# A change to a kernel

A Trainium2 kernel in raw Bass. Each change is traced through the code before it is run; then its result is given, and at the end why.

## The inputs

From the reference program:

~~~python
kernel_name = 'mk_vit_tower_cls_d2_tok_img768_r4_384d76'
~~~

The reference program's inputs, by name, type and shape:

~~~text
x: float32 [4, 3, 512, 192]
cls_tok: float32 [1, 1, 192]
L0_tok_freq_bands: float32 [6]
L0_tok_W: float32 [192, 6912]
L0_attn_norm1_w: float32 [192]
L0_attn_w_in: float32 [192, 780]
L0_attn_conv_w: float32 [384, 4]
L0_attn_w_bc: float32 [384, 96]
L0_attn_D_skip: float32 [6]
L0_attn_w_out: float32 [384, 192]
L0_attn_norm2_w: float32 [192]
L0_attn_ff_w1: float32 [192, 768]
L0_attn_ff_b1: float32 [768]
L0_attn_ff_w2: float32 [768, 192]
L0_attn_ff_b2: float32 [192]
L0_ffn_ln1_g: float32 [192]
L0_ffn_ln1_b: float32 [192]
L0_ffn_in_proj_w: float32 [576, 192]
L0_ffn_in_proj_b: float32 [576]
L0_ffn_out_proj_w: float32 [192, 192]
L0_ffn_out_proj_b: float32 [192]
L0_ffn_ln2_g: float32 [192]
L0_ffn_ln2_b: float32 [192]
L0_ffn_router_w: float32 [8, 192]
L0_ffn_router_b: float32 [8]
L0_ffn_w1: float32 [8, 192, 768]
L0_ffn_b1: float32 [8, 768]
L0_ffn_w2: float32 [8, 768, 192]
L0_ffn_b2: float32 [8, 192]
L1_attn_W: float32 [4, 192, 192]
L1_attn_b: float32 [4, 192]
L1_attn_bn_gamma: float32 [4, 192]
L1_attn_bn_beta: float32 [4, 192]
L1_attn_bn_mean: float32 [4, 192]
L1_attn_bn_var: float32 [4, 192]
L1_ffn_gumbel_weights: float32 [3]
L1_ffn_n1l_g: float32 [192]
L1_ffn_n1l_b: float32 [192]
L1_ffn_n1s_g: float32 [192]
L1_ffn_n1s_b: float32 [192]
L1_ffn_w_qkv: float32 [192, 576]
L1_ffn_w_proj: float32 [192, 192]
L1_ffn_b_proj: float32 [192]
L1_ffn_n2l_g: float32 [192]
L1_ffn_n2l_b: float32 [192]
L1_ffn_n2s_g: float32 [192]
L1_ffn_n2s_b: float32 [192]
L1_ffn_w_fc1: float32 [192, 768]
L1_ffn_b_fc1: float32 [768]
L1_ffn_w_fc2: float32 [768, 192]
L1_ffn_b_fc2: float32 [192]
~~~

## The kernel

This version passes the check below. Parts that the changes do not touch are left out, as marked.

~~~python
from contextlib import ExitStack
import numpy as np
import concourse.bass as bass
from concourse import mybir
ALU = mybir.AluOpType
ACT = mybir.ActivationFunctionType
F32 = mybir.dt.float32
F16 = mybir.dt.float16
I32 = mybir.dt.int32
X = mybir.AxisListType.X
BATCH, SEQ, D = 4, 512, 192
T = SEQ + 1
NT = BATCH * T
TT = 114
NTILE = NT // TT
CW = 3 * TT
NCH = NT // CW
DH = D // 2
NW = SEQ * 3 * D * BATCH // (BATCH * SEQ)
NB2 = 12
HEADS, HD = 12, 16
FF = 4 * D
NF = FF // 128
EXPERTS = 8
DIN, SH, ST, SP = 384, 6, 8, 64
L = 57
NC1 = T // L
NBC = NT // L
LANES = NBC * SH // 2
KT = [(k * TT, min(TT, T - k * TT)) for k in range((T + TT - 1) // TT)]
W_SCALE = 64.0
MAGIC = 12582912.0
TWO_PI = 6.283185
HALF_PI = 1.5707963
CONST = {}
def _constants():
# ... lines 37 to 43 stand in the diff
    parts.append(("swap", swap))
    parts.append(("h48", (p // 8)[:, None] == np.arange(SH)[None]))
    for z in range(2):
        parts.append((f"sel{z}", ((p % SH)[:, None] == (q // 16)[None]) & (((q // 8) % 2) == z)[None]))
    parts.append(("bc", (p // SH)[:, None] == np.arange(NBC // 2)[None]))
    parts.append(("kv", (p // HD)[:, None] == (q // HD)[None]))
    parts.append(("rank", np.broadcast_to(EXPERTS - np.arange(EXPERTS), (128, EXPERTS))))
    at, cols = 0, []
    for name, a in parts:
        CONST[name] = (at, a.shape[1])
        at += a.shape[1]
        cols.append(np.asarray(a, np.float32))
    return np.ascontiguousarray(np.concatenate(cols, 1))
CONSTANTS = _constants()
class Own:
    def __init__(self, eng, sem):
        self.eng, self.sem, self.n = eng, sem, 0
    def did(self, ins):
        self.n += 1
        ins.then_inc(self.sem, 1)
        return ins
    def wait(self, but=0):
        if self.n > but:
            self.eng.wait_ge(self.sem, self.n - but)
class Core:
    def __init__(self, nc, ins):
        self.nc, self.ins, self.sems = nc, ins, []
        self.stored = nc.alloc_semaphore("out_stored")
        self.pair = [nc.alloc_psum_tensor(f"banks{2 * i}{2 * i + 1}", [128, 1024], F32) for i in range(4)]
        self.bank = [self.pair[i // 2][:, i % 2 * 512:(i % 2 + 1) * 512] for i in range(8)]
    def sem(self, name):
        self.sems.append(self.nc.alloc_semaphore(name))
        return self.sems[-1]
    def layer_end(self):
        self.nc.all_engine_barrier()
        self.nc.clear_and_free_semaphores(self.sems)
        self.nc.all_engine_barrier()
        self.sems = []
    def sb(self, ctx, name, shape, dt=F32):
        return ctx.enter_context(self.nc.sbuf_tensor(name, shape, dt))
    def const(self, name, rows=128):
        at, n = CONST[name]
        return self.consts[0:rows, at:at + n]
def bc(ap, shape):
    return ap.broadcast_to(shape)
def load_shared(c, out_ctx):
    nc = c.nc
    c.consts = c.sb(out_ctx, "consts", [128, CONSTANTS.shape[1]])
    c.ones = c.sb(out_ctx, "ones", [128, 512])
    c.hN = c.sb(out_ctx, "hN", [128, NTILE, D])
    loaded, ones_set = c.sem("consts_loaded"), c.sem("ones_set")
    with nc.Block() as block:
        @block.sync
        def _(sp):
            sp.dma_start(c.consts[:, :], c.ins["consts"]).then_inc(loaded, 16)
            sp.wait_ge(loaded, 16)
        @block.vector
        def _(dve):
            dve.memset(c.ones[:, :], 1.0).then_inc(ones_set, 1)
            dve.wait_ge(ones_set, 1)
def layer_buffers(c, ctx):
    c.xN = c.sb(ctx, "xN", [128, NTILE, D])
    c.xT = c.sb(ctx, "xT", [128, 2, NT])
    ones_row = c.sem("ones_row")
    with c.nc.Block() as block:
        @block.vector
        def _(dve):
            dve.memset(c.xT[DH:DH + 1, :, :], 1.0).then_inc(ones_row, 1)
def tok_features(c):
    nc = c.nc
    NCC = 5
    REST = NW % 128
    CC = [(k * 128, min(128, NW - k * 128)) for k in range(NCC)]
    HALF = NT // 2
    with ExitStack() as ctx:
        wT = c.sb(ctx, "tok_wT", [128, 2, NCC, NB2, D], F16)
        rT = c.sb(ctx, "raw_T", [128, NCC, NT])
        freq = c.sb(ctx, "freq", [128, 9])
        with ExitStack() as early:
            w = c.sb(early, "tok_w", [DH, 2, NW * NB2])
# ... lines 124 to 128 left out
            for i in range(BATCH):
                for k, (c0, n) in enumerate(CC):
                    jobs.append(("raw", i, k, n))
            for k, (c0, n) in enumerate(CC):
                for f in range(0, NB2, 2):
                    jobs.append(("w", k, f, n))
# ... lines 135 to 139 left out
            with nc.Block() as block:
                @block.sync
                def _(sp):
                    for b in range(BATCH):
# ... lines 144 to 155 left out
                def _(pe):
                    pe.wait_ge(raw_in, 16 * BATCH)
                    idn = c.const("ident")
                    for n, (kind, a, k, m) in enumerate(jobs):
# ... lines 160 to 170 left out
                        else:
                            if n == BATCH * NCC:
                                pe.wait_ge(w_in, 32)
                            c0 = CC[a][0]
                            for f in range(2):
                                for o in range(2):
                                    s = c0 * NB2 + k + f
                                    src = w[:, o, s:s + (m - 1) * NB2 + 1:NB2]
                                    idw = c.const("ident", DH)[:, 0:DH]
# ... lines 180 to 188 left out
                def _(dve):
                    for b in range(BATCH):
# ... lines 191 to 205 left out
                def _(act):
                    for n, (kind, b, k, m) in enumerate(jobs):
# ... lines 208 to 210 left out
                        act.copy(rT[:, k, b * T + 1:(b + 1) * T], c.bank[n % 8][:, :]).then_inc(ev[1], 1)
# ... lines 212 to 222 left out
        steps = [(hf, k, f, wf) for hf in range(2)
                 for k, f, wf in [(k, f, f) for k in range(NCC - 1) for f in range(6)]
                 + [(NCC - 1, 6 + p, 2 * p) for p in range(3)]]
        per = len(steps) // 2
        with nc.Block() as block:
# ... lines 228 to 233 left out
            def _(dve):
# ... lines 235 to 241 left out
                for n, (hf, k, f, wf) in enumerate(steps):
# ... lines 243 to 258 left out
                low_part(dve, len(steps) - 1, 1)
                write_h(1)
            @block.scalar
            def _(act):
                def high_parts(n):
# ... lines 264 to 267 left out
                    act.copy(fh[:, s, :, 0, :], feat[:, s, :, :]).then_inc(fhigh, 1)
                for n in range(len(steps)):
# ... lines 270 to 279 left out
            def _(pool):
                for n in range(len(steps)):
                    low_part(pool, n, 0)
            @block.tensor
            def _(pe):
                for n, (hf, k, f, wf) in enumerate(steps):
# ... lines 286 to 289 left out
                    for z, y in ((0, 0), (0, 1), (1, 0)):
                        for q in range(2):
                            if z:
                                pe.wait_ge(flow[q], n + 1)
                            for t in range(9):
                                ins = pe.matmul(c.bank[t // 2][0:TT, (t % 2) * D:(t % 2 + 1) * D],
                                                fh[:, s, q, z, t * TT:(t + 1) * TT], wT[:, y, k, 6 * q + wf, :],
                                                start=(n % per == 0 and q == z == y == 0 and t % 2 == 0),
                                                stop=(n % per == per - 1 and q == z == 1), skip_group_check=True)
# ... lines 299 to 303 left out
            def _(sp):
                sp.wait_ge(out_v, 18)
                for b in range(BATCH):
                    t, r = divmod(b * T, TT)
                    sp.dma_start(c.hN[r:r + 1, t, :], c.ins["cls_tok"][0]).then_inc(cls_in, 16)
                sp.wait_ge(cls_in, 16 * BATCH)
# ... lines 310 to 323 left out
def norm(c, name, outer, kind, gains, biases=None, residual=False, split=None):
    nc = c.nc
    with ExitStack() as ctx:
# ... lines 327 to 333 left out
        own_s, gb_in = c.sem(name + "_v_own"), c.sem(name + "_gains_in")
# ... lines 335 to 340 left out
        both = bool(outer and kind)
# ... lines 342 to 351 left out
        with nc.Block() as block:
# ... lines 353 to 362 left out
            def copy_out(eng, par):
                if n_dma:
                    eng.wait_ge(gb_in, 16 * n_dma)
                for n in range(2 * NCH):
# ... lines 367 to 390 left out
                    if split and par == 1:
                        eng.wait_ge(ev[0], ch + 1)
                        eng.wait_ge(ev[1], ch + 1)
                        cols = slice(ch * CW, (ch + 1) * CW)
                        eng.copy(split.h[:, 0:2, cols], split.x[:, :, cols]).then_inc(high, 1)
            def low_part(eng, ch, o):
                eng.wait_ge(high, ch + 1)
                cols, r = slice(ch * CW, (ch + 1) * CW), (128, 64)[o]
# ... lines 399 to 406 left out
            def _(dve):
                own = Own(dve, own_s)
# ... lines 409 to 474 left out
            def _(pe):
                for n in range(2 * NCH):
# ... lines 477 to 480 left out
                    for i in range(3):
                        for p0, c0, k in spans[o]:
                            ps = c.bank[n % 8][p0:p0 + k, i * TT:(i + 1) * TT]
                            y, idn = src[0:TT, 3 * ch + i, c0:c0 + k], c.const("ident", TT)[:, 0:TT]
                            ins = pe.matmul(ps, y, idn, start=True, stop=True) if p0 else pe.transpose(ps, y, idn)
                    ins.then_inc(tp, 1)
def mixer(c):
    with ExitStack() as ctx:
# ... lines 489 to 499 left out
        acT = c.sb(ctx, "C_start_T", [96, NT])
        place = [c.xT[:, o, :].bitcast(F16) for o in range(2)]
        half = Halves()
        half.b = place[0][0:112, 0:NT]
        half.ch = place[0][0:112, NT:2 * NT]
        half.cl = place[1][0:48, 0:NT]
        half.spare = place[1][0:48, NT:2 * NT]
        half.wh = c.sb(ctx, "B_end_high", [128, NBC * 96], F16)
        half.wl = c.sb(ctx, "B_end_low", [L, NBC * 96], F16)
        with ExitStack() as inner:
            mixer_bc(c, inner, raw, gs, ab, zx, acT, half)
        with ExitStack() as inner:
            mixer_chain(c, inner, sg, vT, gs, acT, half, de)
# ... lines 513 to 516 left out
def to_tokens(c, name, loads, terms, row, into=None, spike=None):
# ... lines 518 to 554 left out
def mixer_project(c, sg, vT, coef):
    nc = c.nc
    PROJ = 2 * DIN + 2 * SH
    S3 = T // 3
    with ExitStack() as ctx:
        vpad = c.sb(ctx, "v_padded", [128, 3, BATCH, T + 3])
# ... lines 561 to 567 left out
        pad0, own_s, conv = c.sem("v_pad_zeroed"), c.sem("mixp_v_own"), c.sem("convolved")
        pdone, pcopy, a1, a2 = c.sem("params_done"), c.sem("params_copied"), c.sem("params_act"), c.sem("params_max")
        qs, qt, silu = c.sem("lane_ready"), c.sem("lane_transposed"), c.sem("u_done")
        jobs = [(g, m, b, s) for m in range(3) for b in range(BATCH) for s in range(3) for g in (1, 0)]
        with nc.Block() as block:
# ... lines 573 to 578 left out
            def _(pe):
                pe.wait_ge(w_in, 16)
                for i in range(NBC):
                    for o in range(2):
                        ins = pe.matmul(c.bank[7][0:L, i * 2 * SH:(i + 1) * 2 * SH],
                                        c.xT[0:DH, o, i * L:(i + 1) * L], w[:, o, 2 * DIN:PROJ],
                                        start=(o == 0), stop=(o == 1))
                ins.then_inc(pdone, 1)
                for n, (g, m, b, s) in enumerate(jobs):
                    if n >= 6:
                        pe.wait_ge(ev[n % 2], (n - 6) // 2 + 1)
                    for o in range(2):
                        ins = pe.matmul(c.bank[n % 6][:, 0:S3], w[:, o, g * DIN + m * 128:g * DIN + (m + 1) * 128],
# ... lines 592 to 594 left out
                    if n == len(jobs) // 2:
                        pe.wait_ge(qs, 1)
                        for q in range(3):
                            for g2 in range(2):
                                at = (q * 2 + g2) * L
                                ins = pe.transpose(c.bank[6][0:LANES, at:at + L],
                                                   q3[0:L, q, g2 * LANES:(g2 + 1) * LANES],
                                                   c.const("ident", L)[:, 0:L])
                        ins.then_inc(qt, 1)
            @block.scalar
            def _(act):
# ... lines 606 to 610 left out
                def silu_u(i):
                    m, b = divmod(i, BATCH)
# ... lines 613 to 624 left out
            def _(dve):
                own = Own(dve, own_s)
# ... lines 627 to 633 left out
                def convolve(m, b):
                    o = vT[:, m, b * T:(b + 1) * T]
                    dve.wait_ge(ev[0], 3 * (m * BATCH + b + 1))
# ... lines 637 to 675 left out
def mixer_responses(c, ctx, coef, gs, ab, zx, de, vT, raw):
# ... lines 677 to 684 left out
    own_s, masked = c.sem("scan_steps"), c.sem("lane_masked_ready")
# ... lines 686 to 692 left out
    per = [min(5, NBC - 5 * i) for i in range(8)]
    def bc_range(i):
        return slice(i * 480, i * 480 + per[i] * 96)
    def bc_after(n):
        return n // 3 if n % 3 == 2 and n // 3 < 8 else None
    with nc.Block() as block:
# ... lines 699 to 702 left out
        def _(dve):
            own = Own(dve, own_s)
# ... lines 705 to 733 left out
            for q in range(2):
                vals = [zb[0:P, q, 0:1], g[0:P, q, L - 1, 1:2], g[0:P, q, L - 1, 0:1], zb[0:P, q, 1:2]]
                for j, v in enumerate(vals):
                    dve.tensor_scalar(r[0:P, q, j, :], c.const("bc", P), v, None, ALU.mult).then_inc(masked, 1)
# ... lines 738 to 744 left out
        def _(act):
            for n, (q, t0) in enumerate(jobs):
                k = min(4, L - t0)
                act.wait_ge(tp, n + 1)
                act.copy(gs[0:L, t0:t0 + k, q * P:(q + 1) * P],
                         c.bank[n % 6][0:L, 0:k * P].rearrange("p (a b) -> p a b", a=k)).then_inc(ev, 1)
                i = bc_after(n)
                if i is not None:
                    act.wait_ge(done, i + 1)
                    act.copy(raw[0:L, bc_range(i)], c.bank[6 + i % 2][0:L, 0:per[i] * 96]).then_inc(moved, 1)
        @block.tensor
        def _(pe):
            idn = c.const("ident", P)[:, 0:P]
            for n, (q, t0) in enumerate(jobs):
# ... lines 759 to 761 left out
                pe.wait_ge(own_s, scan_count(t0 + k - 1))
# ... lines 763 to 788 left out
            for j in range(2):
                for q in range(2):
                    at = 256 + j * NBC + q * (NBC // 2)
                    for z in range(2):
                        ins = pe.matmul(c.bank[7][0:96, at:at + NBC // 2], c.const(f"sel{z}", P), r[0:P, q, 2 * j + z, :],
# ... lines 794 to 797 left out
def mixer_bc(c, ctx, raw, gs, ab, zx, acT, half):
# ... lines 799 to 807 left out
    own_s = c.sem("bc_own")
    sm, rt, nd = c.sem("bc_sums"), c.sem("bc_roots"), c.sem("bc_normed_ready")
    names = ("zeroed", "transposed", "high", "low", "start_copied", "end_ready", "end_high", "end_low")
    zeroed, tp, high, low, acd, bwd, bwh, bwl = (c.sem("bc_" + q) for q in names)
    per = [min(5, NBC - 5 * i) for i in range(8)]
    jobs = [(kind, i) for kind in (2, 0, 1) for i in range(0, NBC, 8)]
    with nc.Block() as block:
        @block.tensor
        def _(pe):
            for n, (kind, i) in enumerate(jobs):
# ... lines 818 to 826 left out
                for j in range(i, i + k):
                    src = (bcn[0:L, kind, j * SH:(j + 1) * SH, :].rearrange("p a b -> p (a b)") if kind < 2 else
                           ac[0:L, j * SH:(j + 1) * SH, :, :].rearrange("p a b c -> p (a b c)"))
                    ins = pe.transpose(c.bank[n % 8][0:rows, (j - i) * L:(j - i + 1) * L], src,
                                       c.const("ident", L)[:, 0:L])
                ins.then_inc(tp, 1)
        def job(n):
            kind, i = jobs[n]
            k = min(8, NBC - i)
            return kind, slice(i * L, (i + k) * L), c.bank[n % 8][:, 0:k * L]
        @block.gpsimd
        def _(pool):
            pool.memset(half.b[32:64, :], 0.0).then_inc(zeroed, 1)
            pool.memset(half.ch[32:64, :], 0.0).then_inc(zeroed, 1)
            pool.memset(half.wh[32:64, :], 0.0).then_inc(zeroed, 1)
            pool.wait_ge(bwh, 2)
            pool.tensor_tensor(half.wl[:, :], bwf, half.wh[0:L, :], ALU.subtract).then_inc(bwl, 1)
        @block.scalar
        def _(act):
            act.activation(bcn[0:L].rearrange("p a b c -> p (a b c)"), raw[:, :], ACT.Square).then_inc(squares, 1)
            act.wait_ge(sm, 1)
            act.activation(sr[0:L, :], ss[0:L, :], ACT.Sqrt).then_inc(rt, 1)
            act.wait_ge(zeroed, 3)
            for n in range(len(jobs)):
                kind, cols, ps = job(n)
                if n == len(jobs) - 1:
                    act.wait_ge(bwd, 2)
                    act.copy(half.wh[0:L, :], bwf).then_inc(bwh, 1)
                    act.copy(half.wh[64:64 + L, :], bwf).then_inc(bwh, 1)
                act.wait_ge(tp, n + 1)
                if kind == 0:
                    act.copy(half.b[0:48, cols], ps[0:48]).then_inc(high, 1)
                elif kind == 1:
                    act.copy(half.ch[0:48, cols], ps[0:48]).then_inc(high, 1)
                    act.copy(half.ch[64:112, cols], ps[0:48]).then_inc(high, 1)
                else:
                    act.copy(acT[:, cols], ps[0:96]).then_inc(acd, 1)
        @block.vector
        def _(dve):
            own = Own(dve, own_s)
            dve.wait_ge(squares, 1)
            own.did(dve.tensor_reduce(ss[0:L, :], bcn[0:L].rearrange("p a b c -> p (a b) c"), X, ALU.add))
            own.wait()
            dve.tensor_scalar(ss[0:L, :], ss[0:L, :], 1e-12, None, ALU.add).then_inc(sm, 1)
            dve.wait_ge(rt, 1)
            own.did(dve.reciprocal(ss[0:L, :], sr[0:L, :]))
            own.wait()
            for i in range(8):
                k = per[i] * SH
                dve.tensor_tensor(bcn[0:L, :, i * 30:i * 30 + k, :].rearrange("p z g n -> p g z n"),
                                  raw[0:L, i * 480:i * 480 + k * 2 * ST].rearrange("p (g z n) -> p g z n", z=2, n=ST),
                                  ss[0:L, i * 60:i * 60 + 2 * k].rearrange("p (g z) -> p g z", z=2).unsqueeze(3)
                                  .broadcast_to((L, k, 2, ST)), ALU.mult).then_inc(nd, 1)
            dve.wait_ge(nd, 8)
            for z in range(2):
                dve.tensor_tensor(ac[:, :, z, :], bcn[0:L, 1, :, :],
                                  ab[0:L, z, :].unsqueeze(2).broadcast_to((L, NG, ST)), ALU.mult).then_inc(nd, 1)
            def low_part(n):
                kind, cols, ps = job(n)
                dve.wait_ge(high, n - 4 if kind == 0 else 5 + 2 * (n - 9))
                if kind == 0:
                    dst, hi = half.b[64:112, cols], half.b[0:48, cols]
                else:
                    dst, hi = half.cl[:, cols], half.ch[0:48, cols]
                dve.tensor_tensor(dst, ps[0:48], hi, ALU.subtract).then_inc(low, 1)
            for n in range(5, 10):
                low_part(n)
            dve.wait_ge(nd, 10)
            dve.wait_ge(tp, 5)
            for z in range(2):
                end = zx[0:L, :] if z == 0 else gs[0:L, L - 1, :]
                dve.tensor_tensor(bw[:, :, z, :], bcn[0:L, 0, :, :],
                                  end.unsqueeze(2).broadcast_to((L, NG, ST)), ALU.mult).then_inc(bwd, 1)
            for n in range(10, len(jobs)):
                low_part(n)
def mixer_chain(c, ctx, sg, vT, gs, acT, half, de):
    nc = c.nc
    LOW = 64
    cbh = c.sb(ctx, "C_by_head_high", [112, 2, SH, L], F16)
    cbl = half.spare[:, 0:2 * SH * L].rearrange("p (s h t) -> p s h t", s=2, h=SH)
    mask = c.sb(ctx, "head_mask", [112, SH], F16)
    u = c.sb(ctx, "u_halves", [128, 2, DIN], F16)
    wt = c.sb(ctx, "mix_matrix", [L, 2, SH, L])
    wh = c.sb(ctx, "mix_matrix_high", [128, 2, SH, L], F16)
# ... lines 911 to 917 stand in the diff
             "y_done", "y_used", "tm_parts", "tm_ready", "state_done", "state_ready"]
    (init, cbd_ready, u_t, u_high, u_low, cb_done, wt_ready, wt_high, wt_low, y_done, y_used, tm_parts, tm_ready,
     s_done, s_ready) = map(c.sem, names)
    d_in, own_s = c.sem("D_skip_in"), c.sem("chain_own")
    N = NBC
    steps = [(ch, b, b * NC1 + ch) for ch in range(NC1) for b in range(BATCH)]
    last = N - BATCH
    with nc.Block() as block:
        @block.sync
        def _(sp):
            for e in range(2):
                for k in range(3):
                    h = 2 * k + e
                    sp.dma_start(dsk[64 * e:64 * e + 64, k:k + 1], c.ins["L0_attn_D_skip"][h:h + 1].rearrange(
                        "(a n) -> a n", a=1).broadcast_to((64, 1))).then_inc(d_in, 16)
        @block.gpsimd
        def _(pool):
            pool.memset(u[32:64, :, :], 0.0).then_inc(init, 1)
            pool.memset(wh[32:64, :, :, :], 0.0).then_inc(init, 1)
            pool.memset(mask[32:64, :], 0.0).then_inc(init, 1)
            pool.wait_ge(init, 3)
            pool.tensor_copy(mask[0:48, :], c.const("h48", 48)).then_inc(init, 1)
            pool.wait_ge(init, 4)
            pool.tensor_copy(mask[64:112, :], c.const("h48", 48)).then_inc(init, 1)
            pool.wait_ge(init, 5)
            for n, (ch, b, bc_) in enumerate(steps):
                cols = slice(bc_ * L, (bc_ + 1) * L)
                if n >= 2:
                    pool.wait_ge(cb_done, n - 1)
                pool.tensor_tensor(cbh[:, n % 2, :, :], half.ch[:, cols].unsqueeze(1).broadcast_to((112, SH, L)),
                                   mask[:, :].unsqueeze(2).broadcast_to((112, SH, L)), ALU.mult).then_inc(cbd_ready, 1)
                if n:
                    pool.wait_ge(cbd_ready, 2 * n)
                pool.wait_ge(cbd_ready, 2 * n + 1)
                pool.tensor_tensor(cbl[:, n % 2, :, :], half.cl[:, cols].unsqueeze(1).broadcast_to((48, SH, L)),
                                   mask[0:48, :].unsqueeze(2).broadcast_to((48, SH, L)), ALU.mult
                                   ).then_inc(cbd_ready, 1)
                pool.wait_ge(cbd_ready, 2 * n + 2)
                if n < last:
                    if n >= 2:
                        pool.wait_ge(s_done, n - 1)
                    for z, m in ((0, c.const("ident", 96)[:, 0:96]), (1, c.const("swap", 96))):
                        pool.tensor_tensor(tq[:, z, :], m, de[:, z, bc_:bc_ + 1].broadcast_to((96, 96)),
                                           ALU.mult).then_inc(tm_parts, 1)
                    pool.wait_ge(tm_parts, 2 * n + 2)
                    pool.tensor_tensor(tm[:, n % 2, :], tq[:, 0, :], tq[:, 1, :], ALU.add
                                       ).then_inc(tm_ready, 1)
                    pool.wait_ge(tm_ready, n + 1)
        @block.scalar
        def _(act):
            act.wait_ge(init, 2)
            for n in range(N):
                act.wait_ge(u_t, n + 1)
                if n >= 2:
                    act.wait_ge(y_done, n - 1)
                    act.wait_ge(s_done, min(n - 1, last))
                act.copy(u[0:L, n % 2, :], c.bank[n % 2][0:L, 0:DIN]).then_inc(u_high, 1)
                act.wait_ge(wt_ready, n + 1)
                for r in (0, LOW):
                    act.copy(wh[r:r + L, n % 2, :, :], wt[:, n % 2, :, :]).then_inc(wt_high, 1)
        @block.tensor
        def _(pe):
            def prepare(n):
                ch, b, bc_ = steps[n]
                cols = slice(bc_ * L, (bc_ + 1) * L)
                if n >= 2:
                    pe.wait_ge(u_low, n - 1)
                for k in range(3):
                    ins = pe.transpose(c.bank[n % 2][0:L, k * 128:(k + 1) * 128], vT[:, k, cols], c.const("ident"))
                ins.then_inc(u_t, 1)
                pe.wait_ge(cbd_ready, 2 * n + 2)
                if n >= 2:
                    pe.wait_ge(wt_ready, n - 1)
                ps = c.bank[2 + n % 2][0:L, 0:SH * L]
                pe.matmul(ps, half.b[:, cols], cbh[:, n % 2, :, :].rearrange("p a b -> p (a b)"),
                          start=True, stop=False)
                pe.matmul(ps, half.b[0:48, cols], cbl[:, n % 2, :, :].rearrange("p a b -> p (a b)"),
                          start=False, stop=True).then_inc(cb_done, 1)
            prepare(0)
            for n, (ch, b, bc_) in enumerate(steps):
                if n + 1 < N:
                    prepare(n + 1)
                ybank, sbank = c.bank[4 + n % 2], c.bank[6 + n % 2]
                if n >= 2:
                    pe.wait_ge(y_used, 3 * (n - 1))
                if ch:
# ... lines 1004 to 1023 stand in the diff
                        us = u[:, n % 2, h * SP:(h + 1) * SP]
                        pe.matmul(ps, us[0:LOW + L], wh[0:LOW + L, n % 2, h, :],
                                  start=(ch == 0), stop=False, skip_group_check=True)
                        ins = pe.matmul(ps, us[0:L], wl[:, n % 2, h, :], start=False, stop=True,
                                        skip_group_check=True)
                ins.then_inc(y_done, 1)
        @block.vector
        def _(dve):
            own = Own(dve, own_s)
            def prepare(n):
                ch, b, bc_ = steps[n]
                dve.wait_ge(u_high, n + 1)
                if n >= 2:
                    dve.wait_ge(y_done, n - 1)
                dve.tensor_tensor(u[LOW:LOW + L, n % 2, :], c.bank[n % 2][0:L, 0:DIN], u[0:L, n % 2, :], ALU.subtract
                                  ).then_inc(u_low, 1)
                dve.wait_ge(cb_done, n + 1)
                if n >= 2:
                    dve.wait_ge(wt_high, 2 * (n - 1))
                dve.tensor_tensor(wt[:, n % 2, :, :],
                                  c.bank[2 + n % 2][0:L, 0:SH * L].rearrange("p (a b) -> p a b", a=SH),
                                  gs[0:L, :, bc_ * SH:(bc_ + 1) * SH].rearrange("p t h -> p h t"),
                                  ALU.mult).then_inc(wt_ready, 1)
            def low_part(n):
                dve.wait_ge(wt_high, 2 * (n + 1))
                dve.tensor_tensor(wl[:, n % 2, :, :], wt[:, n % 2, :, :], wh[0:L, n % 2, :, :], ALU.subtract
                                  ).then_inc(wt_low, 1)
            dve.wait_ge(d_in, 96)
            prepare(0)
            low_part(0)
            for n, (ch, b, bc_) in enumerate(steps):
                if n + 1 < N:
                    prepare(n + 1)
                if n < last:
# ... lines 1058 to 1064 stand in the diff
                dve.wait_ge(y_done, n + 1)
                for k in range(3):
                    dve.scalar_tensor_tensor(yd[:, n % 2, k, :], vT[:, k, bc_ * L:(bc_ + 1) * L], dsk[:, k:k + 1],
                                             c.bank[4 + n % 2][:, k * L:(k + 1) * L], ALU.mult, ALU.add
                                             ).then_inc(y_used, 1)
                dve.wait_ge(y_used, 3 * (n + 1))
                o = sg[:, :, bc_ * L:(bc_ + 1) * L]
                own.did(dve.tensor_tensor(o, yd[:, n % 2, :, :], o, ALU.mult))
def mlps(c, name, x, variants, func):
    nc = c.nc
    with ExitStack() as ctx:
        w1f = c.sb(ctx, name + "_w1_in", [128, 2, FF])
        w2f = c.sb(ctx, name + "_w2_in", [128, NF, D])
        w1 = c.sb(ctx, name + "_w1", [128, 2, 3, FF], F16)
        w2 = c.sb(ctx, name + "_w2", [128, 2, NF, 2, D], F16)
        b1 = c.sb(ctx, name + "_b1", [128, 2, NF])
        b2 = c.sb(ctx, name + "_b2", [128, 2, D])
        hid = c.sb(ctx, name + "_hidden", [128, 2, NF, CW])
        hh = c.sb(ctx, name + "_hidden_halves", [128, 2, 2, NF, CW], F16)
        part = c.sb(ctx, name + "_sum", [128, 2, D])
        w1_in, w2_in = c.sem(name + "_w1_loaded"), c.sem(name + "_w2_loaded")
        b_in = [c.sem(name + "_b_in0"), c.sem(name + "_b_in1")]
        w_high, w_scaled, w_split = c.sem(name + "_w_high"), c.sem(name + "_w_scaled"), c.sem(name + "_w_split")
        up, act_done, high, low, down, own_s, added = (
            c.sem(name + q) for q in ("_up", "_act", "_high", "_low", "_down", "_part_own", "_added"))
        sets = [va for k, va in enumerate(variants) if k == 0 or va["w1"] is not variants[k - 1]["w1"]]
        jobs = [(va, next(u for u, su in enumerate(sets) if su["w1"] is va["w1"]), ch)
                for va in variants for ch in va["chunks"]]
        first, final = {}, {}
        for n, (va, u, ch) in enumerate(jobs):
            first.setdefault(u, n)
            final[u] = n
        F2 = NF // 2
        with nc.Block() as block:
            @block.sync
            def _(sp):
                for v, va in enumerate(sets):
                    s = v % 2
                    if v:
                        sp.wait_ge(w_split, 3 * v)
                    w = va["w1"]
                    sp.dma_start(w1f[:, 0, :], w[0:128, :]).then_inc(w1_in, 16)
                    for p in (0, 64):
                        sp.dma_start(w1f[p:p + 64, 1, :], w[128:D, :]).then_inc(w1_in, 16)
                    sp.dma_start(w2f[:, :, :], va["w2"].rearrange("(f p) n -> p f n", p=128)).then_inc(w2_in, 16)
                    if v >= 2:
                        sp.wait_ge(act_done, NF * (final[v - 2] + 1))
                        sp.wait_ge(added, 3 * (final[v - 2] + 1))
                    sp.dma_start(b1[:, s, :], va["b1"].rearrange("(f p) -> p f", p=128),
                                 allow_slow_non_contiguous=True).then_inc(b_in[s], 16)
                    sp.dma_start(b2[:, s, :], va["b2"].rearrange("(a n) -> a n", a=1).broadcast_to((128, D))
                                 ).then_inc(b_in[s], 16)
            def split_weights(v, hi_eng, scale, lo_eng):
                s = v % 2
                highs = [(w1[:, s, 0:2, :], w1f[:, :, :], w1_in, 48), (w2[:, s, :, 0, :], w2f[:, :, :], w2_in, 16)]
                lows = [(w1[:, s, 2, :], w1f[:, 0, :], w1[:, s, 0, :], 1),
                        (w1[64:128, s, 1, :], w1f[64:128, 1, :], w1[64:128, s, 1, :], 1),
                        (w2[:, s, :, 1, :], w2f[:, :, :], w2[:, s, :, 0, :], 2)]
                if hi_eng is not None:
                    if v >= 2:
                        hi_eng.wait_ge(down, 3 * (final[v - 2] + 1))
                    for dst, src, loaded, per in highs:
                        hi_eng.wait_ge(loaded, per * (v + 1))
                        scale(dst, src).then_inc(w_high, 1)
                if lo_eng is not None:
                    if hi_eng is not None:
                        for src, need in ((w1f, 1), (w2f, 2)):
                            lo_eng.wait_ge(w_high, 2 * v + need)
                            lo_eng.tensor_scalar(src[:, :, :], src[:, :, :], W_SCALE, None, ALU.mult
                                                 ).then_inc(w_scaled, 1)
                    for k, (dst, a, b, need) in enumerate(lows):
                        lo_eng.wait_ge(w_high, 2 * v + need)
                        if hi_eng is not None:
                            lo_eng.wait_ge(w_scaled, 2 * (v - 1) + need)
                        if k:
                            lo_eng.wait_ge(w_split, 3 * v + k)
                        if hi_eng is not None:
                            ins = lo_eng.tensor_tensor(dst, a, b, ALU.subtract)
                        else:
                            ins = lo_eng.scalar_tensor_tensor(dst, a, W_SCALE, b, ALU.mult, ALU.subtract)
# ... lines 1145 to 1150 left out
            def _(pe):
# ... lines 1152 to 1166 left out
                for n, (va, v, ch) in enumerate(jobs):
# ... lines 1168 to 1171 left out
                    for i in range(3):
# ... lines 1173 to 1176 left out
                        t = slice(i * TT, (i + 1) * TT)
                        for f in range(NF):
                            def high_products():
                                return pe.matmul(ps, hh[:, n % 2, 0, f, t], w2[:, s, f, :, 0:cols],
                                                 start=(f == 0), stop=(f == NF - 1), skip_group_check=True)
                            if f == 0:
                                high_products()
                            pe.matmul(ps[:, 0, :], hh[:, n % 2, 1, f, t], w2[:, s, f, 0, 0:cols],
                                      start=False, stop=False, skip_group_check=True)
# ... lines 1186 to 1189 left out
            def _(act):
                split_weights(0, act, lambda dst, src: act.activation(dst, src, ACT.Copy, scale=W_SCALE), None)
                for n, (va, v, ch) in enumerate(jobs):
# ... lines 1193 to 1197 left out
                    for f in range(NF):
# ... lines 1199 to 1202 left out
                        if f % 2:
                            act.wait_ge(act_done, m + 1)
                            act.copy(hh[:, n % 2, 0, f - 1:f + 1, :], hid[:, n % 2, f - 1:f + 1, :]).then_inc(high, 1)
            @block.vector
            def _(dve):
                own = Own(dve, own_s)
# ... lines 1209 to 1240 left out
def qkv(c, name, source, bias, q2, kT, v):
    nc = c.nc
    E2 = 64
    with ExitStack() as ctx:
        w = c.sb(ctx, name + "_w", [DH + 1, 2, 3 * D])
        wrow = c.sb(ctx, name + "_rows", [DH, 6, D]) if bias is not None else None
        parts = c.sb(ctx, name + "_parts", [128, 2, 2, HEADS, E2], F16)
# ... lines 1248 to 1252 left out
        tiles = [(b, k) for b in range(BATCH) for k in range(len(KT))]
# ... lines 1254 to 1259 left out
        with nc.Block() as block:
# ... lines 1261 to 1268 left out
            def _(pool):
                pool.memset(parts[:, :, 0, :, :], 0.0).then_inc(init, 1)
                pool.memset(parts[:, :, 1, :, :], 0.0).then_inc(init, 1)
                pool.tensor_copy(idh[:, :], c.const("ident")).then_inc(init, 1)
                pool.memset(v[:, :, :, :, HD:2 * HD], 1.0).then_inc(init, 1)
                pool.wait_ge(init, 4)
                pool.memset(parts[:, :, 1, :, 32:33], -1.0).then_inc(init, 1)
                for n in range(N):
                    m = cols(n)[1]
                    pool.wait_ge(high, n + 1)
                    for z, at in ((0, 33), (1, 16)):
                        pool.tensor_copy(parts[0:m, n % 2, z, :, at:at + HD], parts[0:m, n % 2, z, :, 0:HD]
                                         ).then_inc(again, 1)
            @block.tensor
            def _(pe):
                if bias is not None:
                    pe.wait_ge(w_in, 16)
                    for a in range(6):
                        for o in range(2):
                            ins = pe.transpose(c.bank[a][0:DH, o * DH:(o + 1) * DH],
                                               wrow[:, a, o * DH:(o + 1) * DH], c.const("ident", DH)[:, 0:DH])
# ... lines 1290 to 1312 left out
                for n in range(N):
# ... lines 1314 to 1321 left out
                    for z in range(2):
                        for g in range(HEADS // 2):
                            ins = pe.transpose(turned_bank(n, z)[:, g * TT:g * TT + m],
                                               parts[0:m, n % 2, z, 2 * g:2 * g + 2, :].rearrange("p h e -> p (h e)"),
# ... lines 1326 to 1331 left out
            def _(act):
                act.wait_ge(init, 5)
                for n in range(N + 1):
                    if n < N:
# ... lines 1336 to 1340 left out
                        act.copy(parts[0:m, n % 2, :, :, 0:HD],
# ... lines 1342 to 1344 left out
                        act.copy(v[0:m, b, k, :, 0:HD], c.bank[2 + n % 2][0:m, 0:D].rearrange("p (h e) -> p h e", e=HD)
                                 ).then_inc(v_out, 1)
                    if n:
                        at, m = cols(n - 1)
                        act.wait_ge(turned, 2 * n - 1)
                        for e in range(2):
                            act.copy(q2[64 * e:64 * e + 64, :, e, at:at + m], turned_view(n - 1, 0, 64 * e, 64 * e + 64)
                                     ).then_inc(q_out, 1)
            @block.vector
            def _(dve):
# ... lines 1355 to 1362 left out
                for n in range(N + 1):
                    if n < N:
# ... lines 1365 to 1367 left out
                        for z, to in ((0, 16), (1, 33)):
                            dve.tensor_tensor(parts[0:m, n % 2, z, :, to:to + HD], ps[:, z, :, :],
                                              parts[0:m, n % 2, z, :, 0:HD], ALU.subtract).then_inc(low, 1)
# ... lines 1371 to 1377 left out
def attention(c, name, q2, kT, v, aT):
# ... lines 1379 to 1383 left out
    groups = [(b, j) for b in range(BATCH) for j in range(3)]
    G = len(groups)
    with ExitStack() as ctx:
# ... lines 1387 to 1413 left out
        def copy_max(eng, copy, g, gi):
# ... lines 1415 to 1417 left out
            for e in range(2):
                r = 64 * e + 32
                copy(q2[r:r + 1, 2 * j + gi, e, b * T:(b + 1) * T], bank[r:r + 1, 0:T]).then_inc(mc[gi], 1)
        with nc.Block() as block:
            @block.gpsimd
            def _(pool):
                pool.tensor_copy(idh[:, :], c.const("ident")).then_inc(init, 1)
# ... lines 1425 to 1521 left out
            def _(act):
                def copy_sums(n):
# ... lines 1524 to 1528 left out
                    act.copy(aT[:, j, at:at + HALF], acc[:, 0:HALF]).then_inc(copied, 1)
                copy_max(act, act.copy, 0, 0)
                turned_in = {turn_of(("m", g, 0)): g for g in range(1, G)}
                for n in range(G * NB):
# ... lines 1533 to 1541 left out
                    if n in turned_in:
                        copy_max(act, act.copy, turned_in[n], 0)
# ... lines 1544 to 1553 left out
def attention_layer(c, name, w_qkv, b_qkv, project):
    with ExitStack() as ctx:
        aT = c.sb(ctx, name + "_aT", [128, 3, NT])
        with ExitStack() as inner:
            q2 = c.sb(inner, name + "_q2", [128, HEADS // 2, 2, NT], F16)
            kT = c.sb(inner, name + "_kT", [128, HEADS // 2, NT], F16)
            v = c.sb(inner, name + "_v", [128, BATCH, len(KT), HEADS, 2 * HD])
# ... lines 1561 to 1563 left out
def heads_out(c, name, aT, weights):
    nc = c.nc
    with ExitStack() as ctx:
# ... lines 1567 to 1571 left out
        with nc.Block() as block:
# ... lines 1573 to 1576 left out
            def _(pe):
                for n in range(NTILE + 2):
                    if n < NTILE:
                        if n >= 3:
                            pe.wait_ge(divided, n - 2)
                        for j in range(3):
                            ins = pe.transpose(c.bank[n % 3][0:TT, j * 128:(j + 1) * 128],
                                               aT[:, j, n * TT:(n + 1) * TT], c.const("ident"))
                        ins.then_inc(tokens, 1)
                    i = n - 1
                    if 0 <= i < NTILE:
# ... lines 1588 to 1590 left out
                        for k in range(2):
                            ins = pe.transpose(c.bank[3 + i % 2][0:DH, k * TT:(k + 1) * TT],
                                               o[0:TT, i % 2, k * DH:(k + 1) * DH], c.const("ident", TT)[:, 0:TT])
# ... lines 1594 to 1607 left out
            def _(act):
                for i in range(NTILE):
# ... lines 1610 to 1612 left out
                    act.copy(oT[0:DH, i % 2, :, :], c.bank[3 + i % 2][0:DH, 0:2 * TT].rearrange("p (k t) -> p k t", k=2)
# ... lines 1614 to 1634 left out
def out_proj0(c, ctx, aT):
    nc = c.nc
    row = c.sb(ctx, "outp_rows", [DH, 2, D])
    w = c.sb(ctx, "outp_w", [DH + 1, 2, D])
    w_in, b_in, tp, placed = (c.sem("outp_w" + x) for x in ("_in", "_bias_in", "_turned", "_placed"))
    with nc.Block() as block:
# ... lines 1641 to 1653 left out
        def _(pe):
            pe.wait_ge(w_in, 16)
            for o in range(2):
                for a in range(2):
                    ins = pe.transpose(c.bank[o][0:DH, a * DH:(a + 1) * DH], row[:, a, o * DH:(o + 1) * DH],
                                       c.const("ident", DH)[:, 0:DH])
                ins.then_inc(tp, 1)
    heads_out(c, "outp", aT, lambda i: w)
def route(c, x, comb):
    nc = c.nc
    E = EXPERTS
    with ExitStack() as ctx:
        row = c.sb(ctx, "router_rows", [E, D])
# ... lines 1667 to 1675 left out
        own_s, shifted, exped = c.sem("route_own"), c.sem("logits_shifted"), c.sem("router_exp")
        chunk, biased = c.sem("logits_chunk"), c.sem("logits_biased")
        with nc.Block() as block:
# ... lines 1679 to 1683 left out
            def _(pe):
                pe.wait_ge(w_in, 32)
                for o, k in ((0, 128), (1, 64)):
                    ins = pe.transpose(c.bank[1][0:k, o * E:(o + 1) * E], row[:, o * 128:o * 128 + k],
                                       c.const("ident", E)[:, 0:E])
# ... lines 1689 to 1695 left out
                for i in range(NTILE):
                    pe.wait_ge(biased, i // 3 + 1)
                    ins = pe.transpose(c.bank[0][0:TT, i * E:(i + 1) * E], lT[:, i * TT:(i + 1) * TT],
                                       c.const("ident", E)[:, 0:E])
# ... lines 1700 to 1710 left out
            def _(dve):
                own = Own(dve, own_s)
# ... lines 1713 to 1722 left out
                rank = c.const("rank", TT).unsqueeze(1).broadcast_to((TT, NTILE, E))
# ... lines 1724 to 1762 left out
def spiking(c):
    nc = c.nc
    NK, S3 = len(KT), T // 3
    with ExitStack() as ctx:
        wT = c.sb(ctx, "sp_wT", [DH + 1, 4, 2, D])
        qs = c.sb(ctx, "q_spikes", [DH, 2, NT], F16)
        ks = c.sb(ctx, "k_spikes", [128, BATCH, NK, D], F16)
        vs = c.sb(ctx, "v_spikes", [128, BATCH, NK, D], F16)
        kv = c.sb(ctx, "kv_counts", [DH, BATCH, 2, DH], F16)
        x3 = c.sb(ctx, "xa_spikes", [DH + 1, 2, NT])
        with ExitStack() as early:
# ... lines 1774 to 1777 left out
            w_in, var_r, sq_r, own_s = c.sem("sp_in"), c.sem("sp_var"), c.sem("sp_sqrt"), c.sem("sp_own")
            scaled, tp, placed = c.sem("sp_scaled"), c.sem("sp_turned"), c.sem("sp_placed")
            with nc.Block() as block:
# ... lines 1781 to 1797 left out
                def _(dve):
                    own = Own(dve, own_s)
# ... lines 1800 to 1823 left out
                def _(pe):
                    pe.wait_ge(scaled, 8)
                    for n in range(8):
                        w, o = divmod(n, 2)
                        for a in range(2):
                            ins = pe.transpose(c.bank[n][0:DH, a * DH:(a + 1) * DH], wr[:, w, a, o * DH:(o + 1) * DH],
                                               c.const("ident", DH)[:, 0:DH])
                        ins.then_inc(tp, 1)
        kjobs = [("kv", w, b, k) for w in (1, 2) for b in range(BATCH) for k in range(NK)]
        qjobs = [("q", m, ch, 0) for m in range(2) for ch in range(NCH)]
        cjobs = [("count", b, m, 0) for b in range(BATCH) for m in range(2)]
        xjobs = [("x", b, m, s) for b in range(BATCH) for m in range(2) for s in range(3)]
        jobs = kjobs + qjobs + cjobs + xjobs
        done, spiked, x3_ones = c.sem("sp_done"), c.sem("sp_spiked"), c.sem("sp_ones")
        with nc.Block() as block:
# ... lines 1839 to 1871 left out
            def _(dve):
                for n, (kind, a, b, k) in enumerate(jobs):
# ... lines 1874 to 1880 left out
                    elif kind == "count":
                        ins = dve.tensor_tensor(kv[:, a, b, :], bank[0:DH, 0:DH], c.const("kv", DH), ALU.mult)
# ... lines 1883 to 1890 left out
def small_proj(c, g, ctx, aT):
    nc = c.nc
    w = c.sb(ctx, "proj_w", [DH + 1, 2, 2, D])
    w_in, own_s = c.sem("proj_in"), c.sem("proj_own")
    with nc.Block() as block:
# ... lines 1896 to 1902 left out
        def _(dve):
            own = Own(dve, own_s)
# ... lines 1905 to 1914 left out
    half = NTILE // 2
    heads_out(c, "proj", aT, lambda i: w[:, i // half, :, :])
def last_mlps(c, g, x):
# ... lines 1918 to 1921 left out
    for k in range(3):
        variants.append(dict(w, terms=terms[k], n=WIDTHS[k], gain=lambda t, k=k: g[0:TT, k:k + 1],
                             chunks=range(NCH // 2, NCH)))
    mlps(c, "last", x, variants, ACT.Gelu)
def write_out(c, out):
    nc = c.nc
    summed, stored = c.sem("out_summed"), c.stored
    with nc.Block() as block:
        @block.vector
        def _(dve):
            for k in range(3):
                s = slice(6 * k, 6 * k + 6)
                dve.tensor_tensor(c.hN[0:TT, s, :], c.hN[0:TT, s, :], c.xN[0:TT, s, :], ALU.add).then_inc(summed, 1)
        @block.sync
        def _(sp):
            view = out.rearrange("b t d -> (b t) d").rearrange("(i p) d -> p i d", p=TT)
            for k in range(3):
                s = slice(6 * k, 6 * k + 6)
# ... lines 1940 to 1993 left out
def kernel(**inputs):
# ... lines 1995 to 1999 left out
    arrays, ins = {}, {}
# ... lines 2001 to 2003 left out
        ins[name] = nc.dram_tensor(f"in_{name}_dram", a.shape, _mybir.dt.from_np(a.dtype), kind="ExternalInput").ap()
    out = nc.dram_tensor("out_0_dram", (BATCH, T, D), F32, kind="ExternalOutput").ap()
# ... lines 2006 to 2008 left out
~~~

## The check

Each version is built for the chip and then run in the instruction-level simulator with its race detector on. The run must end, and the outputs must be finite and agree with the reference within bounds. A version can fail by a data race, a semaphore race, a deadlock, NaN or inf, wrong values, a read of memory that it has not written, or a refusal by the build. The simulator fills memory that was never written with NaN and refuses most reads of bytes that still belong to an earlier tile.

## Change 1, to the kernel above

~~~diff
--- before.py
+++ after.py
@@ -37,7 +37,7 @@
     p = np.arange(128)
     parts = [("ident", np.eye(128))]
     row_h, row_z, row_n = p // 16, (p // 8) % 2, p % 8
-    parts.append(("bd", (row_h[:, None] == (np.arange(DIN) // SP)[None]) & (p < 96)[:, None]))
+    parts.append(("bd", row_h[:, None] % 2 == (p // SP)[None]))
     q = np.arange(96)
     swap = np.zeros((128, 96))
     swap[q, (q // 16) * 16 + (1 - (q // 8) % 2) * 8 + q % 8] = 1
@@ -911,7 +911,7 @@
     wl = c.sb(ctx, "mix_matrix_low", [L, 2, SH, L], F16)
     tm = c.sb(ctx, "transition", [96, 2, 96])
     tq = c.sb(ctx, "transition_part", [96, 2, 96])
-    state = c.sb(ctx, "state", [96, BATCH, 2, DIN])
+    state = c.sb(ctx, "state", [96, BATCH, 2, 2 * SP])
     yd = c.sb(ctx, "y_plus_Du", [128, 2, 3, L])
     dsk = c.sb(ctx, "D_skip", [128, 3])
     names = ["chain_set", "cbd_ready", "u_transposed", "u_high", "u_low", "cb_done", "wt_ready", "wt_high", "wt_low",
@@ -1004,20 +1004,26 @@
                     pe.wait_ge(s_ready, n - BATCH + 1)
                 pe.wait_ge(u_low, n + 1)
                 if n < last:
-                    ps = sbank[0:96, 0:DIN]
                     if ch:
                         pe.wait_ge(tm_ready, n + 1)
-                        pe.matmul(ps, tm[:, n % 2, :], state[:, b, (ch - 1) % 2, :], start=True, stop=False)
-                    pe.matmul(ps, half.wh[0:LOW + L, bc_ * 96:(bc_ + 1) * 96], u[0:LOW + L, n % 2, :],
-                              start=(ch == 0), stop=False)
-                    pe.matmul(ps, half.wl[:, bc_ * 96:(bc_ + 1) * 96], u[0:L, n % 2, :],
-                              start=False, stop=True).then_inc(s_done, 1)
+                    for j in range(3):
+                        r, uc = slice(32 * j, 32 * j + 32), slice(j * 128, (j + 1) * 128)
+                        ps, wc = sbank[r, 0:2 * SP], slice(bc_ * 96 + 32 * j, bc_ * 96 + 32 * j + 32)
+                        if ch:
+                            pe.matmul(ps, tm[r, n % 2, r], state[r, b, (ch - 1) % 2, :], start=True, stop=False,
+                                      skip_group_check=True)
+                        pe.matmul(ps, half.wh[0:LOW + L, wc], u[0:LOW + L, n % 2, uc],
+                                  start=(ch == 0), stop=False, skip_group_check=True)
+                        ins = pe.matmul(ps, half.wl[:, wc], u[0:L, n % 2, uc],
+                                        start=False, stop=True, skip_group_check=True)
+                    ins.then_inc(s_done, 1)
                 pe.wait_ge(wt_high, 2 * (n + 1))
                 pe.wait_ge(wt_low, n + 1)
                 for k in range(3):
                     if ch:
-                        pe.matmul(ybank[:, k * L:(k + 1) * L], state[:, b, (ch - 1) % 2, k * 128:(k + 1) * 128],
-                                  acT[:, bc_ * L:(bc_ + 1) * L], start=True, stop=False, skip_group_check=True)
+                        r = slice(32 * k, 32 * k + 32)
+                        pe.matmul(ybank[:, k * L:(k + 1) * L], state[r, b, (ch - 1) % 2, :],
+                                  acT[r, bc_ * L:(bc_ + 1) * L], start=True, stop=False, skip_group_check=True)
                     for e in range(2):
                         h = 2 * k + e
                         ps = ybank[64 * e:64 * e + 64, k * L:(k + 1) * L]
@@ -1058,7 +1064,7 @@
                     dve.wait_ge(s_done, n + 1)
                     if ch >= 2:
                         dve.wait_ge(y_done, n - BATCH + 1)
-                    dve.tensor_tensor(state[:, b, ch % 2, :], c.bank[6 + n % 2][0:96, 0:DIN], c.const("bd", 96),
+                    dve.tensor_tensor(state[:, b, ch % 2, :], c.bank[6 + n % 2][0:96, 0:2 * SP], c.const("bd", 96),
                                       ALU.mult).then_inc(s_ready, 1)
                 if n + 1 < N:
                     low_part(n + 1)
~~~

### Trace

1. The hunks in order.
   - `_constants`: "bd" goes from [128, DIN=384] to [128, 128]. The mask becomes `row_h % 2 == p // SP`, and the `p < 96` term goes. Later columns of `consts` shift.
   - `mixer_chain` allocation: `state` goes from [96, 4, 2, 384] to [96, 4, 2, 128].
   - PE state update (banks 6 and 7): three matmuls over 96 x 384 become three groups j of up to three matmuls. Each group is at `sbank[32j:32j+32, 0:128]`, and one `s_done` increment follows them all.
   - PE y product (banks 4 and 5): the operands are `state[r, b, ...]` and `acT[r, ...]` with r = 32k..32k+31, in place of all 96 rows and a 128-column slice.
   - DVE masking: it reads `bank[6 + n % 2][0:96, 0:128]`, multiplies by `c.const("bd", 96)`, and writes 128 columns of `state`.

2. Mask shape. `row_h[:, None] % 2` is [128,1] and `(p // SP)[None]` is [1,128]. `%` binds tighter than `==`, so the result is [128,128]. SP = 64 and DIN are set before `CONSTANTS = _constants()`. `const("bd", 96)` gives [96,128], equal to the PSUM slice and to `state[:, b, ch % 2, :]`. Rows 96..127 no longer carry zeros, but the printed user takes only 96 rows. Offsets are recomputed by `CONST[name] = (at, a.shape[1])`, and `c.consts` takes `CONSTANTS.shape[1]`. Whether a left-out line also uses "bd" is not visible; the printed uses are this one only.

3. Does the packing keep the values? Old row p belonged to head p//16, and old column c to head c//64. New row p sits in group j = p//32, with heads 2j (first 16 rows) and 2j+1.
   - New columns 0..63 and 64..127 stand for u columns 128j..128j+127, which are the same two heads.
   - The mask keeps row_h%2 = 0 with columns 0..63 and row_h%2 = 1 with columns 64..127. Row 40: head 2, group 1, keeps columns 0..63, that is u columns 128..191 = head 2. Row 85: head 5, group 2, keeps 64..127, that is u columns 320..383 = head 5. Both are right.

4. Transition. Can dropping the off-diagonal parts of `tm` lose a term? `tm` is the sum of `ident * de` and `swap * de`. `swap[q, (q // 16) * 16 + ...]` stays inside one block of 16, so every nonzero of `tm` lies in a 32 x 32 diagonal block. `tm[r, n % 2, r]` holds it whole: j = 2 takes rows and columns 64..95. The product with `state[r]` gives [32,128], the shape of `ps`.

5. Source term. `wc = bc_ * 96 + 32j` picks the 32 columns of heads 2j and 2j+1 among a block's 96. `u[..., uc]` picks their 128 columns. For `wh`, K = LOW + L = 121 on both operands; for `wl`, K = 57 on both. At n = 0, j = 2: `wh[0:121, 64:96]` and `u[0:121, 0, 256:384]` give 32 x 128. Rows 57..63 of `wh` and `u` come from the memsets of 32:64 together with the copies, and no new row is read. The unwanted head-cross products inside a group are removed by the mask, as step 3 shows.

6. Legality of operands. The `tm` and `state` slices start at the same partitions 0, 32, 64; the output starts at 32j; K = M = 32. The `wh` and `wl` operands start at partition 0 with output at 32j and M = 32. `state[r]` and `acT[r]` both start at 32k, K = 32, with output 128 x 57. The Trainium skill's tensor-engine page allows tile starts 0/32/64/96, taken from the operands' and output's start partitions. The output is 128 fp32 = 512 bytes in one bank. No fault here.

7. Accumulation bits. Three groups share bank 6 or 7. Does `start=True` of j = 1 erase group 0? The Trainium skill's PSUM page gives the zero region as the bank times the quadrants written. M = 32 at 32j touches exactly quadrant j, so groups 0, 1, 2 are independent, and each is finished before the next opens. At ch = 0 the `wh` matmul has `start=(ch == 0)`; at ch > 0 the `tm` matmul starts and `wh` has start False. Each quadrant therefore gets one start per step, and all 96 x 128 elements are written before DVE reads them.

8. y product. At k = 1, head 2 should reach output partitions 0..63 and head 3 partitions 64..127. `state[32:64, ...]` is nonzero for rows 32..47 in columns 0..63 and rows 48..63 in columns 64..127, so the mapping holds. Old rows outside the pair multiplied masked zeros, so dropping them changes nothing. The output `ybank[:, kL:(k+1)L]` and its start flag are as before: the start for k + 1 clears bits only after group k is complete.

9. Row tiles. The k = 2 matmul reads rows 64..95 of the array. Its predecessor on PE is the k = 1, e = 1 `wl` matmul with K = 57 in rows 0..63, writing partitions 64..127 of the same bank. Can these collide? The PSUM page warns about writes from different row tiles into one bank x quadrant, measured within one tiling mode. These two tiles differ in size (64 rows against 32), and the Trainium skill does not say what happens across modes. At k = 0 and k = 1 the rows overlap the predecessor's. In the state update, j = 2 (rows 64..95) follows `wl` of j = 1 in quadrant 1, while it writes quadrant 2. So one possible hardware concern remains at k = 2. For the check, both writes are on one engine, whose matmuls the tensor-engine page says start and complete in program order, so no cross-engine unordered pair exists. The columns also differ: L..2L against 2L..3L. The concern stays open as a risk, not a finding.

10. Semaphores. `s_done` was incremented once per step and still is, by `ins`, the j = 2 `wl` matmul. In-order completion makes it cover j = 0 and 1. Pool's `wait_ge(s_done, n - 1)`, ACT's `min(n - 1, last)` and DVE's `wait_ge(s_done, n + 1)` keep their counts: n = 0 gives 1, n = 2 needs 1 on Pool, and the final value is `last`. `ins` is reassigned later by the y part before `ins.then_inc(y_done, 1)`, so neither increment lands on the wrong instruction.

11. State reuse. PE reads slot (ch-1)%2 after `pe.wait_ge(s_ready, n - BATCH + 1)`: n = 4 needs 1, which is DVE's write for n = 0. DVE rewrites slot ch%2 at ch >= 2 after `y_done >= n - BATCH + 1`; at n = 8 that is 5, past step 4, whose state and y products read slot 0. At the last chunk n >= last there is no update, and the y read still has its `s_ready` wait. The sbank reuse by step n + 2 keeps `wait_ge(y_used, 3 * (n - 1))`, which comes after DVE's masked read in DVE's order. The new footprint is a subset of the old one, so no fresh overlap appears.

12. Weighing. Shapes, heads, masks, flags and counts all close. SBUF use shrinks. The riskiest new access is the k = 2 row-tile product of step 9. In program order it is followed by the printed `ins.then_inc(y_done, 1)`, and its quadrant x bank has no other engine's access in flight. A bank conflict is the leading alternative, and a pass is the forecast.

Verdict before the run: it passes the check (chance of passing: 88 in 100).

### Result

The version failed with a data race.

~~~text
PsumBankConflict: PSUM bank conflict (core 0): PE WRITE(banks45) and the earlier PE WRITE(banks45) both use PSUM bank 4, partitions 0-31, and nothing orders them: the earlier instruction is PE instruction #3848 and engine PE is only synchronized with PE instructions through #3821. PSUM collision: two Tensor Engine matmuls from different row tiles (stationary operands at SBUF partitions 0 and 32, tiling mode 32x128) write the same PSUM bank quadrant (partitions 0-127 and 0-127) without ordering. The PE array runs different row tiles of one tiling mode concurrently; on trn2 this is NRT error 1004 (PSUM_COLLISION) at 4 or more fp32 columns per matmul and silently wrong sums at 1-2 columns.
Prior Instruction I-7725 :  PE Matmult wait:S[wt_low]>=5 out=[dt.float32@banks45_set:[[1024, 128], [1, 57]]] in=[dt.float32@C_start_T_set+57:[[2052, 32], [1, 57]], dt.float32@state_set:[[1024, 32], [1, 128]]] start_tensor_calc=True stop_tensor_calc=False tile_size=(32, 128) tile_position=(0, 0) 
Current Instruction I-7730 :  PE Matmult out=[dt.float32@banks45_set+57:[[1024, 128], [1, 57]]] in=[dt.float32@C_start_T_set+65721:[[2052, 32], [1, 57]], dt.float32@state_set+32768:[[1024, 32], [1, 128]]] start_tensor_calc=True stop_tensor_calc=False tile_size=(32, 128) tile_position=(32, 0) 
~~~

## Trying a fix

The message names two PE writes to bank 4. I-7725 waits for `wt_low` >= 5, so it is the k = 0 state product of n = 4, at row tile 0. I-7730 writes at column offset 57, reads `acT` at 65721 = 32 * 2052 + 57, and is k = 1 at row tile 32. Both are 32x128 tiles over all four quadrants. Slicing `state` and `acT` by `r` set this off; all three products formerly started at row 0. Step 9 compared k = 2 only with the `wl` matmul before it and trusted program order. The k = 1 and k = 2 pair has the same fault. A repair needs each product complete before the next starts. No bank is spare, so a semaphore orders them. The `tm` products write different quadrants; `y_used` orders reuse of the y bank.

~~~diff
--- before.py
+++ after.py
@@ -919,5 +919,5 @@
     (init, cbd_ready, u_t, u_high, u_low, cb_done, wt_ready, wt_high, wt_low, y_done, y_used, tm_parts, tm_ready,
      s_done, s_ready) = map(c.sem, names)
-    d_in, own_s = c.sem("D_skip_in"), c.sem("chain_own")
+    d_in, own_s, y_rows = c.sem("D_skip_in"), c.sem("chain_own"), c.sem("y_row_tiles")
     N = NBC
     steps = [(ch, b, b * NC1 + ch) for ch in range(NC1) for b in range(BATCH)]
@@ -1023,6 +1023,11 @@
                     if ch:
                         r = slice(32 * k, 32 * k + 32)
-                        pe.matmul(ybank[:, k * L:(k + 1) * L], state[r, b, (ch - 1) % 2, :],
-                                  acT[r, bc_ * L:(bc_ + 1) * L], start=True, stop=False, skip_group_check=True)
+                        if k:
+                            pe.wait_ge(y_rows, 2 * (n - BATCH) + k)
+                        ins = pe.matmul(ybank[:, k * L:(k + 1) * L], state[r, b, (ch - 1) % 2, :],
+                                        acT[r, bc_ * L:(bc_ + 1) * L], start=True, stop=False,
+                                        skip_group_check=True)
+                        if k < 2:
+                            ins.then_inc(y_rows, 1)
                     for e in range(2):
                         h = 2 * k + e
~~~

Products k = 0 and 1 increment on completion, and k = 1 and 2 wait for them. At n = 4 the waits are 1 and 2, at n = 5 they are 3 and 4, so the counts match two increments per step from `BATCH` on. Every increment is waited for, and none depends on a later instruction, so no deadlock arises. The last `ins` still carries `y_done`. The remaining risk is a later fault that the first one hid, such as another row-tile pair; none shows in the printed lines. Chance of passing: 91 in 100.

The patched version passed the check.

The run confirms that waiting between the three state products clears the message; the patched version was not run on a chip. It cures the fault and keeps the whole change. "A repair needs each product complete before the next starts" is too strong: three products that each take all 96 state rows from partition 0, with the rows of the other two groups set to zero in the moving operand, would share one row tile and need no such wait.

## Why change 1 failed

The deciding rule is in the message and in the PSUM page: writes from different row tiles of one mode, with no wait between them, can collide in one bank quadrant, disjoint columns included. Before the change every state product read all state rows from partition 0, so they shared one row tile and queue order was enough. Whether the four intervening matmuls of other tile heights would keep a pair apart on a chip is not settled.

The trace in hindsight. Step 9 went wrong. It raised row tiles but compared each product only with its immediate predecessor, across tiling modes, and never one state product with the next. It then closed on "both writes are on one engine, whose matmuls the tensor-engine page says start and complete in program order". The PSUM page it cited makes different row tiles in one bank a matter for software synchronization. "The columns also differ" was no defence either, because that page guards bank by quadrant. "So one possible hardware concern remains at k = 2" was too narrow: the reported pair is k = 0 and k = 1.

The line `r = slice(32 * k, 32 * k + 32)` with `ybank[:, k * L:(k + 1) * L]` showed three row tiles, one bank, all quadrants and no wait.

Step 12 repeats the error by weighing only "no other engine's access". Step 6 called the starts legal, which is true but settles legality only. The state update escapes for the reason in step 7: group j writes its own quadrant.

To carry over. When a change slices matmul operands to different 32-partition starts, compare every pair of matmuls from different row tiles of one tiling mode that write the same PSUM bank and quadrant with no completion wait between them, not only neighbours; neither PE program order nor disjoint columns makes such a pair safe.
